# A change to a kernel

A Trainium2 kernel in raw Bass. Each change is traced through the code before it is run; then its result is given, and at the end why.

## The inputs

From the reference program:

~~~python
kernel_name = 'mk_gnn_preln_d4_gnn_r8_0593c1'
~~~

The reference program's inputs, by name, type and shape:

~~~text
x: float32 [6250, 128]
src: int32 [106250]
dst: int32 [106250]
edge_attr_128: float32 [106250, 128]
node_type_3: int32 [6250]
L0_gnn_global_context: float32 [64]
L0_gnn_Wk: float32 [3, 128, 128]
L0_gnn_Wq: float32 [3, 128, 128]
L0_gnn_Wv: float32 [3, 128, 128]
L0_gnn_rel_att: float32 [8, 16, 16]
L0_gnn_rel_msg: float32 [8, 16, 16]
L0_gnn_rel_pri: float32 [8]
L0_gnn_Wa: float32 [3, 128, 128]
L0_gnn_skip: float32 [3]
L0_gnn_ln_g: float32 [128]
L0_gnn_ln_b: float32 [128]
L0_gnn_film_w: float32 [64, 256]
L0_gnn_film_b: float32 [256]
L2_gnn_W_root: float32 [128, 128]
L2_gnn_b_root: float32 [128]
L2_gnn_W_msg: float32 [128, 128]
L2_gnn_W_src: float32 [128, 128]
L2_gnn_W_dst: float32 [128, 128]
L2_gnn_W_edge: float32 [128, 128]
L3_gnn_W_l: float32 [128, 128]
L3_gnn_b_l: float32 [128]
L3_gnn_W_r: float32 [128, 128]
L3_gnn_gamma: float32 [128]
L3_gnn_beta: float32 [128]
~~~

## The kernel

This version passes the check below. Parts that the changes do not touch are left out, as marked.

~~~python
import numpy as np
import concourse.bass as bass
from concourse import mybir
from contextlib import ExitStack
F32 = mybir.dt.float32
BF16 = mybir.dt.bfloat16
I32 = mybir.dt.int32
ALU = mybir.AluOpType
ACT = mybir.ActivationFunctionType
AX = mybir.AxisListType
P = 128
D = 128
# ... lines 13 to 18 left out
QUAD = 4
RING = 4
DEEP = 8
UNROLL = 8
BEHIND = 3
PIECE = 7
EARLY = 2
GROUP = 16
# ... lines 27 to 58 left out
def wait(eng, sem, value):
    if isinstance(value, int) and value <= 0:
        return
    eng.wait_ge(sem, value)
def build(nc, sz, a):
    NB, NS, T = sz.blocks, sz.slots, sz.tiles
    NQ, PARTS = sz.quads, sz.parts
    LIVE = sz.live
    ctx = ExitStack()
    with ctx:
        def sb(name, shape, dt=F32):
            return ctx.enter_context(nc.sbuf_tensor(name, shape, dt))
        def sem(name):
            return ctx.enter_context(nc.semaphore(name))
        def dram(name, shape, dt=F32):
            return nc.dram_tensor(name, shape, dt, kind="Internal").ap()
        tab2 = dram("tab2", (NS * P, 2 * D))
        tab1 = dram("tab1", (NS * P, D))
# ... lines 77 to 80 left out
        reld = dram("reld", (T, P), BF16)
# ... lines 82 to 84 left out
        X = sb("X", [P, NS, D])
        H = sb("H", [P, NS, D])
# ... lines 87 to 93 left out
        SCR = sb("SCR", [P, 3072])
        S = sb("S", [P, RING, QUAD, P])
        ST = sb("ST", [P, 2, QUAD, P])
# ... lines 97 to 101 left out
        ident = sb("ident", [P, P])
        iota = sb("iota", [P, P])
        MASK = sb("MASK", [P, NS, TYPES])
# ... lines 105 to 138 left out
        SRCM = MV[:, :, :, :].rearrange("p r j d -> p (r j d)")[:, 0:T]
        DSTM = MV[:, :, :, :].rearrange("p r j d -> p (r j d)")[:, T:T + sz.cols * (P + 1)].rearrange("p (c e) -> p c e", c=sz.cols)
        SRCALL = SRCM.bitcast(I32)
        RELALL = MV[:, :, :, :].rearrange("p r j d -> p (r j d)")[:, T:2 * T]
# ... lines 143 to 148 stand in the diff
        QD = [PB[1 + r][:, :].rearrange("p (j d) -> p j d", j=QUAD) for r in range(2)]
        HOP = PB[3][:, 3 * P:4 * P]
        ENDS = PB[3][0:1, 2 * P:4 * P]
        CARRIES = PB[3][:, 3 * P:3 * P + 2]
        BREAKS = PSA[:, :, :, :].rearrange("p r j d -> p (r j d)")[0:1, 0:PARTS * P]
        IOTAP = PB[0][:, 0:P]
        GATEP = PB[3][:, :].rearrange("p (j d) -> p j d", j=QUAD)
        dve_done = sem("dve_done")
        consts = sem("consts")
        def edge_sems(n):
# ... lines 159 to 165 stand in the diff
        reg_note = "computed on the chip from the tile's position, always in range"
        def at(i, u, d, ring=RING):
            v = u + d
            i = i + v // UNROLL if v // UNROLL else i
            v %= UNROLL
            return i * UNROLL + v, v % ring, i * (UNROLL // ring) + v // ring, v
        def valid(q):
            return not isinstance(q, int) or 0 <= q < NQ
        def live(q):
            return not isinstance(q, int) or 0 <= q < LIVE
# ... lines 176 to 179 left out
        def gathered_by(q, slot, turn):
            if not isinstance(q, int):
                return (turn + 1) * QUAD * 16
            return 16 * sum(position(k) < LIVE * QUAD for n in range(slot, q + 1, RING) for k in range(n * QUAD, n * QUAD + QUAD))
# ... lines 184 to 189 left out
        LAG = sz.part_iters + 1
# ... lines 191 to 221 left out
        TURNS_ALL = sz.turns
        per_iter = UNROLL // QUAD
        WTURNS_ALL, WLIVE = sz.whole_turns, sz.whole_live
# ... lines 225 to 232 left out
        def whole_turn(i, u, d):
            return turn_at(i, u, d, WTURNS_ALL)
# ... lines 235 to 362 left out
        ON_ACT = (NS, NS * 3 // 5, NS * 21 // 50)
# ... lines 364 to 514 left out
        def dve_proj(dve, n, plan=None):
            s = proj[n]
            dve.sem_inc(s["inputs"], 1)
            def copy(dst, src):
                return nc.vector.tensor_scalar(dst, src, 1.0, None, ALU.mult)
            def step(b, r):
# ... lines 521 to 536 left out
                if has_block(m) and n == 1:
                    dve.wait_ge(s["evacuated"], m + 1)
                    nc.vector.bn_stats(STATS[:, bass.ds(m, 1), :].rearrange("p o k -> p (o k)"),
                                       QT[:, bass.ds(m, 1), :].rearrange("p o d -> p (o d)")).then_inc(stats_taken, 1)
# ... lines 541 to 543 left out
                if has_block(m):
                    dve.wait_ge(s["multiplied"], m + 1)
                    ps = PB[2 + rm]
# ... lines 547 to 557 left out
                    copy(STG[:, rm, :], ps[:, 0:2 * D]).then_inc(s["evacuated"], 1)
            pairs(dve, step, 2 if n == 0 else 4, PLAN_LEAD if n == 0 else 2)
            dve.wait_ge(s["evacuated"], NS)
        def sp_tiles(sp, k):
# ... lines 562 to 564 left out
            rows = slice(k * GROUP, (k + 1) * GROUP)
            sp.dma_start(flagd.rearrange("t (c k) e -> k t c e", k=ROWS_OF)[k], STARTS[rows, :, :]).then_inc(tiles_stored, 16)
            sp.dma_start(reld.rearrange("(c h t g) e -> h g t c e", h=PER_COL, t=GROUP, g=sz.chunk)[k // sz.chunk, k % sz.chunk],
                         RELB[rows, :, :]).then_inc(tiles_stored, 16)
        def sp_proj(sp, n):
            s = proj[n]
            def step(b, r):
# ... lines 572 to 577 left out
                    sp.wait_ge(tiles_stored, STORES)
                    sp.dma_start(BROW[:, :], metad[0:1, :]).then_inc(rows_in, 16)
                sp.wait_ge(s["evacuated"], b + 1)
                sp.dma_start(tab2[bass.ds(b * P, P), :], STG[:, r, :]).then_inc(s["stored"][r], 16)
# ... lines 582 to 587 stand in the diff
        mv_loaded = [sem(f"mv_loaded{r}") for r in range(RING)]
# ... lines 589 to 595 stand in the diff
        mixed_out = sem("mixed_out")
        settled = {k: sem(k + "_gated") for k in ("dve_step", "spread_out", "rows_normed")}
        rows_stored = sem("rows_stored")
        sage = {k: sem(k + "_sage") for k in ("mean_put", "own_put", "sage_turned", "sage_copied", "sage_multiplied", "dve_step", "spread_out",
                                              "rows_normed", "gelu_out", "rows_final")}
        may_go = sem("may_go")
        MIX_STEPS = 4
        GATE_STEPS, GATE_USED, GATE_SPREAD, GATE_FACTORS = 9, 4, 7, 9
        SAGE_STEPS, SAGE_BIASED, SAGE_SPREAD, SAGE_FACTORS, SAGE_SCALED = 7, 1, 3, 5, 7
        rows_read = {0: scored["multiplied"], 2: ps[2]["agg_done"], 3: gated["multiplied"], 4: ps[4]["agg_done"]}
        PROD = SCR[:, 0:1024].rearrange("p (r j d) -> p r j d", r=2, j=QUAD)
        ABUF = SCR[:, 1024:1280].rearrange("p (r c) -> p r c", r=2)
        WMW = D + HEADS + 1
        WM = SCR[:, 1280:1280 + 2 * QUAD * WMW].rearrange("p (r j d) -> p r j d", r=2, j=QUAD)
        AE = SCR[:, 2400:2656].rearrange("p (r c) -> p r c", r=2)
        ATS = SCR[:, 2656:2912].rearrange("p (r e) -> p r e", r=2)
        LOH = SCR[:, 0:2048].bitcast(BF16).rearrange("p (r j c) -> p r j c", r=2 * RING, j=QUAD)
        HIH = SCR[:, 2048:2048 + RING * QUAD * NS].bitcast(BF16).rearrange("p (r j c) -> p r j c", r=2 * RING, j=QUAD)
        HN = SCR[:, 0:2 * D].rearrange("p (r d) -> p r d", r=2)
        HNT = SCR[:, 2 * D:4 * D].rearrange("p (r d) -> p r d", r=2)
        MIXED = SCR[:, 4 * D:8 * D].rearrange("p (r d) -> p r d", r=2)
        HC = LIVE * QUAD
        LO = FLG[:, 0:HC // 2].bitcast(BF16)
# ... lines 619 to 626 stand in the diff
        YB = SCR[:, 8 * D:10 * D].rearrange("p (r d) -> p r d", r=2)
        eps_col, minus_p = small[:, 14:15], small[:, 15:16]
        TS = MASK[:, :, :].rearrange("p b t -> p (b t)")[:, 0:32].rearrange("p (r k) -> p r k", r=2)
        ATP = PB[3][:, 0:P]
        AEP = PB[3][:, P:2 * P]
        HISTP = PB[2][:, 0:NS]
        def registers(eng, row, q, most):
            _, values = nc.values_load_multi_w_load_instructions(
                row[0:1, bass.ds(q * QUAD, QUAD)], engines=[eng.engine], min_val=0, max_val=most,
                skip_runtime_bounds_check_because=reg_note)
            return values
        def turn_block(eng, t, row=0):
            return nc.values_load(TURNS[0:1, bass.ds(row * P + t, 1)], engines=[eng.engine], min_val=0, max_val=NB if row == 0 else NB - 2,
                                  skip_runtime_bounds_check_because=reg_note)
        def whole_block(eng, t, row=0):
            return nc.values_load(WTURNS[0:1, bass.ds(row * (P // 2) + t, 1)], engines=[eng.engine], min_val=0,
                                  max_val=NB if row == 0 else NB - 2, skip_runtime_bounds_check_because=reg_note)
# ... lines 644 to 646 left out
        def line_of(tab, b):
            return tab[:, bass.ds(b, 1), :].rearrange("p o d -> p (o d)")
        def in_order(k):
            m, k = divmod(k, GROUP * sz.chunk)
            t, g = divmod(k, sz.chunk)
# ... lines 652 to 657 stand in the diff
        def pool_gathers(pool, n, rows, table):
            s = ps[n]
            ring = len(s["gathered"])
            for q in range(NQ if n == 0 else LIVE):
                slot, turn = q % ring, q // ring
                if n == 0 and all(position(k) >= LIVE * QUAD for k in range(q * QUAD, q * QUAD + QUAD)):
                    continue
                if turn:
                    pool.wait_ge(rows_read[n], q - ring + 1)
                    if n == 0:
                        pool.wait_ge(mv_stored[slot], turn * 16)
                    pool.sem_inc(may_go, 1)
                for j in range(QUAD):
                    k = q * QUAD + j if n == 0 else in_order(q * QUAD + j)
# ... lines 672 to 678 stand in the diff
        def _(pool):
            nc.gpsimd.memset(ident[:, :], 0.0).then_inc(consts, 1)
            pool.wait_ge(consts, 1)
            nc.gpsimd.affine_select(out=ident[:, :], in_=ident[:, :], compare_op=ALU.not_equal, fill=1.0,
# ... lines 683 to 688 left out
            nc.gpsimd.indirect_dma_start(
                out=DSTI, out_offset=None, in_=a["dst_pm"],
                in_offset=bass.IndirectOffsetOnAxis(ap=row_i[:, 0:1], axis=0)).then_inc(dst_loaded, 16)
            pool.wait_ge(planned, WINDOWS_KNOWN)
            pool.sem_inc(may_go, 1)
            for c in range(NC):
                for src, dst in ((a["src_win"], SRCW), (a["dst_win"], DSTW)):
                    nc.gpsimd.indirect_dma_start(
                        out=dst[:, c, :], out_offset=None, in_=src,
# ... lines 698 to 703 left out
                    nc.gpsimd.dma_start(flags[h:P - HEADS:HEADS, :, sz.span:sz.span + 1], starts[1:GROUP, :, 0:1]).then_inc(flags_in, 16)
                run = sz.chunk * GROUP
                if PARTS > 1:
                    nc.gpsimd.dma_start(LASTK[0:1, 1:PARTS], metad[2:3, run - 1:(PARTS - 1) * run:run]).then_inc(flags_in, 16)
# ... lines 708 to 714 stand in the diff
            nc.gpsimd.tensor_copy(REL[:, :], SCR[:, 0:T]).then_inc(reordered, 1)
            pool.wait_ge(planned, LAID_OUT)
            for c_ in range(NC):
                for src, dst in ((a["src_win"], SRCALL[:, c_ * P:(c_ + 1) * P]), (a["dst_win"], DSTM[:, c_, :].bitcast(I32))):
                    nc.gpsimd.indirect_dma_start(
# ... lines 720 to 728 stand in the diff
                slot = q % DEEP
                if q >= DEEP:
                    pool.wait_ge(ps[4]["agg_done"], q - DEEP + 1)
                    pool.sem_inc(may_go, 1)
                for j in range(QUAD):
                    k = q * QUAD + j
                    nc.gpsimd.indirect_dma_start(
                        out=whole_rows(q, j), out_offset=None, in_=tab1,
                        in_offset=bass.IndirectOffsetOnAxis(ap=SRCALL[:, k:k + 1], axis=0),
                    ).then_inc(ps[4]["gathered"][slot], 16)
        def sp_mixed(sp):
            def store(t, r):
                sp.wait_ge(mixed["staged"], t + 1)
                sp.sem_inc(may_go, 1)
                wait(sp, mixed_out, t * 16)
                sp.sem_inc(may_go, 1)
                b = turn_block(sp, t)
                sp.dma_start(tab2[bass.ds(b * P, P), :], MIXED[:, r, :]).then_inc(mixed_out, 16)
            for r in range(2):
                store(r, r)
            for t in range(2, TURNS_ALL // 2 * 2):
                store(t, t % 2)
            if TURNS_ALL % 2:
                store(TURNS_ALL - 1, 0)
        def sp_edge_rows(sp):
            def step(i, u):
                q, slot, turn, v = at(i, u, 0)
# ... lines 756 to 765 stand in the diff
                    sp.wait_ge(ps[3]["agg_done"], LIVE)
                    sp.sem_inc(may_go, 1)
                    sp.dma_start(BROWW, wholed).then_inc(rows_in, 16)
                due_now = turn_at(i, u, 10)
                if due_now:
# ... lines 771 to 779 stand in the diff
                wait(sp, out_stored, t * 16)
# ... lines 781 to 787 stand in the diff
            def row(q, slot):
                wait(sp, scored["st_made"], q - RING + 1)
                sp.sem_inc(may_go, 1)
                sp.dma_start(RELROW0[:, slot, :], relt.rearrange("(q r) e -> q (r e)", r=QUAD)[bass.ds(q, 1), :]
                             .to_broadcast([P, QUAD * P])).then_inc(row_loaded[slot], 16)
            def step(i, u, scores, messages):
                q, slot, _, _ = at(i, u, EARLY)
                if scores and valid(q):
                    row(q, slot)
                q, slot, turn, _ = at(i - LAG, u, 0)
                if messages and valid(q):
                    sp.wait_ge(mv_stored[slot], (turn + 1) * 16)
                    sp.sem_inc(may_go, 1)
                    wait(sp, weighted["weighted"], q - RING + 1)
                    sp.sem_inc(may_go, 1)
                    sp.dma_start(MV[:, slot, :, :].rearrange("p j d -> p (j d)"),
                                 mvd[bass.ds(q, 1), :, :].rearrange("o p f -> (o p) f")).then_inc(mv_loaded[slot], 16)
                q, slot, turn, _ = at(i, u, 0)
                if scores and valid(q):
                    sp.wait_ge(s["gathered"][slot], gathered_by(q, slot, turn))
                    sp.sem_inc(may_go, 1)
                    sp.dma_start(mvd[bass.ds(q, 1), :, :].rearrange("o p (j d) -> (o p) j d", j=QUAD),
                                 G2[:, slot, :, D:2 * D]).then_inc(mv_stored[slot], 16)
            def step_and_store(i, u, scores, messages):
                step(i, u, scores, messages)
                if i * UNROLL + u == LATE_FROM + WHOLE_STORED_AT:
                    sp.wait_ge(planned, LAID_OUT)
                    sp.sem_inc(may_go, 1)
# ... lines 816 to 824 left out
        def _(sp):
# ... lines 826 to 836 left out
            with nc.allow_non_contiguous_dma(reason="columns of a few words"):
                for dst, src in loads:
                    sp.dma_start(dst, src).then_inc(w_loaded, 16)
                sp.dma_start(X[:, :, :], a["x"].rearrange("(b p) d -> p b d", p=P)).then_inc(x_loaded, 16)
# ... lines 841 to 848 left out
            sp.wait_ge(ps[1]["rows_added"], T)
# ... lines 850 to 857 left out
            table, half_act = tab1.rearrange("(b p) d -> p b d", p=P), ON_ACT[2] // 2
            for some in (slice(0, half_act), slice(ON_ACT[2], NS), slice(half_act, ON_ACT[2])):
# ... lines 860 to 863 left out
                sp.dma_start(table[:, some, :], H[:, some, :]).then_inc(table_out, 16)
# ... lines 865 to 876 left out
            sp.wait_ge(mixed_out, 16 * TURNS_ALL)
# ... lines 878 to 885 left out
            sp.dma_start(a["out"][last * P:sz.nodes, :], X[0:sz.nodes - last * P, last, :]).then_inc(out_stored, 16)
            sp.wait_ge(out_stored, 16 * (WTURNS_ALL + 1))
        def pe_agg(pe, n, q, slot, par, rhs, width, banks=None, depth=2):
            s = ps[n]
# ... lines 890 to 894 left out
        def pe_sage(pe, i, u):
            now = whole_turn(i, u, 2)
            if now:
                t, r = now
                pe.wait_ge(sage["mean_put"], t + 1)
# ... lines 900 to 906 stand in the diff
            if now:
                t, r = now
                pe.wait_ge(sage["sage_copied"], t + 1)
                nc.tensor.matmul(SAGEP[r], TURNED[:, r, 0, :], W[:, 0:D], start=True, stop=False)
                nc.tensor.matmul(SAGEP[r], TURNED[:, r, 1, :], W[:, D:2 * D], start=False, stop=True
                                 ).then_inc(sage["sage_multiplied"], 1)
        def pe_mean(pe):
            def step(i, u):
                q, slot, turn, v = at(i, u, 0)
                pe_sage(pe, i, u)
                if q < WLIVE:
                    _, deep, round_, _ = at(i, u, 0, DEEP)
                    pe.wait_ge(ps[4]["gathered"][deep], (round_ + 1) * 64)
# ... lines 920 to 930 left out
        def pe_degree(pe):
            s, t_ = ps[2], mixed
            def step(i, u, hist):
                q, slot, turn, v = at(i, u, 0)
                now = early_turn(i, u, 3, hist)
                if now:
# ... lines 937 to 939 left out
                    nc.tensor.transpose(PB[1][:, r * P:(r + 1) * P], HN[:, r, :], ident[:, :]).then_inc(t_["turned"], 1)
                now = early_turn(i, u, 4, hist)
                if now:
# ... lines 943 to 945 left out
                    own = PB[2 + r][:, 3 * D:4 * D]
                    nc.tensor.matmul(PB[2 + r][:, :], HNT[:, r, :], W[:, 0:4 * D], start=True, stop=False, skip_group_check=True)
                    nc.tensor.matmul(own, ident[:, :], HN[:, r, :], start=False, stop=False, skip_group_check=True)
                    nc.tensor.matmul(own, ident[:, :], ROWS[:, 0, :], start=False, stop=True, skip_group_check=True
                                     ).then_inc(t_["multiplied"], 1)
# ... lines 951 to 972 left out
                _, deep, round_, _ = at(i, u, 0, DEEP)
                pe.wait_ge(s["gathered"][deep], (round_ + 1) * 64)
# ... lines 975 to 977 left out
        def _(pe):
# ... lines 979 to 1009 left out
            def step(i, u, scores, messages):
                q, slot, turn, v = at(i, u, -1)
                if scores and valid(q):
                    pe.wait_ge(s["st_made"], q + 1)
                    wait(pe, s["multiplied"], q - 1)
# ... lines 1015 to 1019 left out
                q, slot, turn, v = at(i, u, -3)
                if scores and valid(q) and v % 4 == 3:
# ... lines 1022 to 1026 left out
                    nc.tensor.transpose(ATP, ABUF[:, (v // 4) % 2, :], ident[:, :]).then_inc(s["grp_turned"], 1)
                q, slot, turn, v = at(i - LAG, u, 0)
                if isinstance(i, int) and i in hooks[1:] and u == 4:
                    pe.wait_ge(rescaled, hooks.index(i))
                if messages and valid(q) and v % 4 == 0:
# ... lines 1032 to 1038 left out
                    nc.tensor.transpose(AEP, ATS[:, (v // 4) % 2, :], ident[:, :]).then_inc(w["grp_turned"], 1)
                q, slot, turn, v = at(i - LAG, u, -3)
# ... lines 1041 to 1047 left out
                if isinstance(i, int) and i == LAG - 1 and u == UNROLL - 1:
                    for n in range(2):
                        hop(*((BRKC[:, n * PARTS + k:n * PARTS + k + 1], ident[:, :], BREAKS[:, k * P:(k + 1) * P]) for k in range(PARTS)))
# ... lines 1051 to 1053 left out
            pe.wait_ge(mixed["settled"], TURNS_ALL)
            pe.wait_ge(rows_in, 16 * (1 + PARTS))
            s = gated
            def step(i, u):
                q, slot, turn, v = at(i, u, 0)
                if live(q):
                    blocks = registers(pe, BROW, q, NB)
                    pe.wait_ge(ea_loaded[slot], (turn + 1) * 64)
                    wait(pe, s["gate_done"], 2 * (q - 1))
                    for j in range(QUAD):
                        nc.tensor.matmul(QD[v % 2][:, j, :], EA[:, slot, j, :], W[:, 4 * D:5 * D], start=j == 0, stop=False,
                                         skip_group_check=True)
                    pe.wait_ge(s["st_made"], q + 1)
                    for j in range(QUAD):
# ... lines 1068 to 1075 stand in the diff
                    pe.wait_ge(s["multiplied"], q + 1)
                    pe_agg(pe, 3, q, slot, v % 2, lambda j: RHS[:, v % 2, j, :], 2 * D)
            steps(pe, step, 1)
            pe.wait_ge(w_next, 16 * 12)
# ... lines 1080 to 1082 left out
        def _(act):
# ... lines 1084 to 1089 left out
            def normalise(src, dst, func):
# ... lines 1091 to 1093 left out
                for b in range(ON_ACT[turn_no[0] - 1]):
                    nc.scalar.activation(dst[:, b, :], src[:, b, :], func, bias=st1[:, b:b + 1],
                                         scale=st2[:, b:b + 1]).then_inc(normed, 1)
            def turn_root(s, i, u, d, every, nth, turns=TURNS_ALL):
                now = turn_at(i, u, d, turns)
                if now:
                    t, r = now
                    act.wait_ge(s["dve_step"], t * every + nth)
                    nc.scalar.activation(TS[:, r, 8:9], TS[:, r, 7:8], ACT.Sqrt, bias=eps_col).then_inc(s["spread_out"], 1)
            def act_degree(act):
                t_ = mixed
                def step(i, u, hist):
                    now = early_turn(i, u, 5, hist)
                    if now:
                        t, r = now
                        act.wait_ge(t_["multiplied"], t + 1)
                        act.sem_inc(may_go, 1)
                        if not isinstance(t, int) or t >= 2:
                            act.wait_ge(mixed_out, (t - 1) * 16)
                            act.sem_inc(may_go, 1)
                        nc.scalar.copy(line_of(QT, turn_block(act, t)), PB[2 + r][:, 2 * D:3 * D])
                        nc.scalar.copy(MIXED[:, r, :], PB[2 + r][:, 0:2 * D]).then_inc(t_["staged"], 1)
                    now = early_turn(i, u, 3, hist)
                    if now:
                        t, r = now
                        act.wait_ge(t_["turned"], t + 1)
                        wait(act, t_["multiplied"], t - 1)
                        nc.scalar.copy(HNT[:, r, :], PB[1][:, r * P:(r + 1) * P]).then_inc(t_["copied"], 1)
                    now = early_turn(i, u, 2, hist)
                    if now:
                        t, r = now
                        act.wait_ge(t_["factors"], t * 2 + 2)
                        act.sem_inc(may_go, 1)
                        if not isinstance(t, int) or t >= 2:
                            act.wait_ge(t_["multiplied"], t - 1)
                            act.sem_inc(may_go, 1)
                        nc.scalar.activation(HN[:, r, :], line_of(X, turn_block(act, t)), ACT.Relu, bias=TS[:, r, 9:10],
                                             scale=TS[:, r, 8:9]).then_inc(t_["rows_normed"], 1)
                    now = early_turn(i, u, 0, hist)
                    if now:
                        t, r = now
                        act.wait_ge(t_["dve_step"], t * MIX_STEPS + MIX_STEPS)
                        nc.scalar.activation(TS[:, r, 8:9], TS[:, r, 7:8], ACT.Sqrt, bias=eps_col).then_inc(t_["spread_out"], 1)
# ... lines 1137 to 1142 left out
            for k in range(2):
                nc.scalar.copy(W3[:, :, k * D:(k + 1) * D], PB[1 + k][:, 0:3 * D].rearrange("p (t d) -> p t d", t=3)).then_inc(w_made, 1)
# ... lines 1145 to 1147 left out
            def norm_row(b):
                line = lambda tab: tab[:, bass.ds(b, 1), 0:D].rearrange("p o d -> p (o d)")
                nc.scalar.activation(line(H), line(X), ACT.Relu, bias=st1[:, bass.ds(b, 1)],
                                     scale=st2[:, bass.ds(b, 1)]).then_inc(normed, 1)
# ... lines 1152 to 1164 left out
            def step(i, u, scores, messages):
                q, slot, turn, v = at(i - LAG, u, -1)
                if messages and valid(q) and v % 4 == 0:
                    act.wait_ge(w["grp_turned"], group_of(i - LAG, u, -1) + 1)
                    wait(act, w["weighted"], q - QUAD)
                    nc.scalar.copy(AE[:, (v // 4) % 2, :], AEP).then_inc(w["grp_copied"], 1)
                q, slot, turn, v = at(i - LAG, u, -2)
                if messages and valid(q):
                    wait(act, ps[1]["agg_done"], q - 1)
# ... lines 1174 to 1177 left out
                q, slot, turn, v = at(i, u, 0)
                if scores and valid(q):
                    act.wait_ge(row_loaded[slot], (turn + 1) * 16)
                    far = RELROW0[:, slot, :]
                    nc.scalar.activation(far, far, ACT.Square, bias=minus_p).then_inc(s["far_known"], 1)
                    wait(act, s["q_spread"], q - 1)
                    act.wait_ge(s["far_known"], q + 1)
                    nc.scalar.activation(ST[:, v % 2, :, :].rearrange("p j e -> p (j e)"), far, ACT.Relu, bias=1.0, scale=-1.0
                                         ).then_inc(s["st_made"], 1)
                q, slot, turn, v = at(i, u, -3)
                if scores and valid(q) and v % 4 == 3:
                    g = group_of(i, u, -3)
                    act.wait_ge(s["grp_turned"], g + 1)
                    nc.scalar.copy(ring_group(g), ATP).then_inc(s["grp_copied"], 1)
                q, slot, turn, v = at(i - LAG, u, 0)
                if messages and valid(q) and v % 4 == 0:
                    g = group_of(i - LAG, u, 0)
                    wait(act, w["grp_turned"], g - 1)
                    nc.scalar.copy(ATS[:, (v // 4) % 2, :], ring_group(g)).then_inc(w["grp_staged"], 1)
            layer0_steps(act, step, exponentials)
            root(ALPHA2)
            act_proj(act, 1)
            normalise(QT, QT, ACT.Identity)
            normalise(X, H, ACT.Relu)
            act.wait_ge(turns_in, 32)
# ... lines 1203 to 1213 stand in the diff
                if live(q):
                    act.wait_ge(s["pre_done"], q + 1)
                    wait(act, ps[3]["agg_done"], q - 1)
                    nc.scalar.activation(RHS[:, v % 2, :, D:2 * D], QD[v % 2], ACT.Sigmoid).then_inc(s["gate_done"], 1)
                    wait(act, s["multiplied"], q)
# ... lines 1219 to 1226 stand in the diff
                    t, r = now
                    act.wait_ge(settled["dve_step"], t * GATE_STEPS + GATE_FACTORS)
# ... lines 1229 to 1235 stand in the diff
            act.wait_ge(settled["rows_normed"], TURNS_ALL)
            s = sage
            act.wait_ge(turns_in, 32)
            def step(i, u):
                now = whole_turn(i, u, 2)
                if now:
                    t, r = now
                    act.wait_ge(s["sage_turned"], t + 1)
                    wait(act, s["sage_multiplied"], t - 1)
                    nc.scalar.copy(TURNED[:, r, :, :].rearrange("p k d -> p (k d)"), PB[1][:, 0:2 * P]).then_inc(s["sage_copied"], 1)
                turn_root(s, i, u, 4, SAGE_STEPS, SAGE_SPREAD, WTURNS_ALL)
                now = whole_turn(i, u, 5)
                if now:
                    t, r = now
                    act.wait_ge(s["dve_step"], t * SAGE_STEPS + SAGE_FACTORS)
                    nc.scalar.activation(YB[:, r, :], YB[:, r, :], ACT.Identity, bias=TS[:, r, 9:10],
                                         scale=TS[:, r, 8:9]).then_inc(s["rows_normed"], 1)
                now = whole_turn(i, u, 6)
                if now:
# ... lines 1255 to 1266 stand in the diff
                q, slot, turn, v = at(i, u, 0)
                n = shared_at(q, SHARED_ADD)
                if n is not None:
                    row = line_of(acc3, shared(dve, 0, n))
                    dve.wait_ge(shared_done, n + 1)
                    dve.wait_ge(ps[4]["rows_added"], (q - BEHIND) * QUAD)
                    wait(dve, shared_added, n)
                    nc.vector.tensor_tensor(row, row, SHAREDP[n % 2], ALU.add).then_inc(shared_added, 1)
                qa, aslot, _, _ = at(i, u, -BEHIND)
# ... lines 1276 to 1293 left out
            dve.wait_ge(ps[4]["rows_added"], WLIVE * QUAD)
        def degree(dve, c_, onehot, row_adder, stats, factors, out_known):
            t_ = mixed
            def step(i, u, hist):
                q, slot, turn, v = at(i, u, -BEHIND)
                add = row_adder(2, acc3, D, q, slot, banks=PSQ)
                q, slot, turn, v = at(i, u, 0)
# ... lines 1301 to 1363 left out
        def _(dve):
# ... lines 1365 to 1375 left out
            def row_adder(n, acc, width, q, par, on=True, banks=PSA):
# ... lines 1377 to 1380 left out
                def add(j):
                    rows = acc[:, bass.ds(blocks[j], 1), :].rearrange("p o d -> p (o d)")
# ... lines 1383 to 1795 left out
            def step(i, u, scores, messages):
                q, slot, turn, v = at(i - LAG, u, -4)
# ... lines 1798 to 1804 left out
                q, slot, turn, v = at(i, u, -2)
# ... lines 1806 to 1810 left out
                    v_.tensor_tensor(PROD[:, v % 2, :, :], G2[:, slot, :, 0:D], QD[v % 2], ALU.mult).then_inc(s["multiplied"], 1)
# ... lines 1812 to 1842 left out
            dve.wait_ge(ps[1]["rows_added"], T)
# ... lines 1844 to 1886 left out
            def mix_stats(s, t, r):
                b = turn_block(dve, t)
                both, x_row = line_of(acc2, b), line_of(X, b)
                c_ = TurnChain(s, t * MIX_STEPS)
                c_(v_.scalar_tensor_tensor(x_row, both[:, 0:D], OUTDEG[:, bass.ds(b, 1)], x_row, ALU.mult, ALU.add))
                dve.sem_inc(may_go, 1)
                c_(v_.tensor_scalar(both, both, 0.0, None, ALU.mult))
                dve.sem_inc(may_go, 1)
                turn_stats(c_, mixed, x_row, r)
            degree(dve, c, onehot, row_adder, mix_stats, mix_factors, out_known)
            s, s_ = gated, settled
            def chain(t, done):
                return TurnChain(s_["dve_step"], t * GATE_STEPS + done)
            def step(i, u):
                q, slot, turn, v = at(i, u, 0)
                if live(q):
                    onehot(3, q, slot)
# ... lines 1904 to 1910 stand in the diff
                    add(j)
                now = turn_at(i, u, 4)
                if now:
                    t, r = now
                    turn_factors(chain(t, GATE_SPREAD), s_, t, r)
                    dve.sem_inc(may_go, 1)
                now = turn_at(i, u, 0)
                if now:
                    t, r = now
                    both = line_of(acc2, turn_block(dve, t))
                    c_ = chain(t, 0)
                    wait(dve, ps[3]["rows_added"], tiles_by(t, 0))
                    c_(v_.tensor_scalar(both[:, D:2 * D], both[:, D:2 * D], 1e-6, None, ALU.max))
                    dve.sem_inc(may_go, 1)
                    c_(v_.reciprocal(both[:, D:2 * D], both[:, D:2 * D]))
                now = turn_at(i, u, 1)
                if now:
# ... lines 1928 to 1932 left out
                    wait(dve, ps[3]["rows_added"], tiles_by(t, QUAD))
# ... lines 1934 to 1936 left out
                if now:
# ... lines 1938 to 1941 left out
                    wait(dve, ps[3]["rows_added"], tiles_by(t, 2 * QUAD))
                    c_(v_.tensor_scalar(used, used, 0.0, None, ALU.mult))
                    dve.sem_inc(may_go, 1)
                    turn_stats(c_, s_, line_of(X, b), r)
            steps(dve, step, after(4))
            dve.wait_ge(ps[3]["rows_added"], LIVE * QUAD)
            s_ = sage
            def sage_rows(i, u):
                now = whole_turn(i, u, 7)
                if now:
# ... lines 1952 to 1955 left out
                    v_.tensor_tensor(line_of(X, b), line_of(X, b), YB[:, r, :], ALU.add).then_inc(s_["rows_final"], 1)
# ... lines 1957 to 1969 left out
                if now:
                    t, r = now
                    c_ = TurnChain(s_["dve_step"], t * SAGE_STEPS)
                    dve.wait_ge(s_["sage_multiplied"], t + 1)
# ... lines 1974 to 1977 left out
                if now:
                    t, r = now
                    wait(dve, s_["sage_turned"], t - 1)
# ... lines 1981 to 1989 left out
def kernel(x, src, dst, edge_attr_128, node_type_3, **w):
# ... lines 1991 to 1995 left out
    rows = sz.slots * P
# ... lines 1997 to 2001 left out
    def windows(v, value, before=0):
# ... lines 2003 to 2034 left out
~~~

## The check

Each version is built for the chip and then run in the instruction-level simulator with its race detector on. The run must end, and the outputs must be finite and agree with the reference within bounds. A version can fail by a data race, a semaphore race, a deadlock, NaN or inf, wrong values, a read of memory that it has not written, or a refusal by the build. The simulator fills memory that was never written with NaN and refuses most reads of bytes that still belong to an earlier tile.

## Change 1, to the kernel above

~~~diff
--- before.py
+++ after.py
@@ -143,6 +143,10 @@
         RHS = FLG[:, 0:2 * QUAD * 2 * D].rearrange("p (r j d) -> p r j d", r=2, j=QUAD)
         G2 = G[:, :].rearrange("p (r j d) -> p r j d", r=RING, j=QUAD)
         G1 = G[:, :].rearrange("p (r j d) -> p r j d", r=DEEP, j=QUAD)
+        HF = H[:, :, :].rearrange("p b d -> p (b d)")
+        half_ring = RING * QUAD * 2 * D
+        G2FAR = HF[:, 0:half_ring].rearrange("p (r j d) -> p r j d", r=RING, j=QUAD)
+        STAGED = HF[:, half_ring:half_ring + 2 * D].rearrange("p (r d) -> p r d", r=2)
         PSA = ctx.enter_context(nc.psum_tensor("PSA", [P, 2, QUAD, 2 * D], F32))
         PB = [ctx.enter_context(nc.psum_tensor(f"PB{i}", [P, 512], F32)) for i in range(4)]
         PSQ = PSA[:, :, :, :].rearrange("p r j d -> p (r j d)").rearrange("p (r j d) -> p r j d", r=BEHIND + 1, j=QUAD)
@@ -159,7 +163,7 @@
             s = {"onehot_ready": sem(f"onehot_ready_{n}")} if n != "scores" else {}
             if n != "scores":
                 s |= {k: sem(f"{k}_{n}") for k in ("agg_done", "rows_added")}
-            if n != "messages":
+            if n not in ("messages", "gated"):
                 s["gathered"] = [sem(f"gathered{r}_{n}") for r in range(DEEP if n in ("degree", "mean") else RING)]
             return s
         block = ctx.enter_context(nc.Block())
@@ -582,6 +586,9 @@
             pairs(sp, step, 0, PLAN_LEAD)
         names = ("scores", "messages", "degree", "gated", "mean")
         ps = [edge_sems(n) for n in names]
+        ps[3]["gathered"] = ps[2]["gathered"]
+        GATHERED_BEFORE = [len(range(r, LIVE, DEEP)) for r in range(DEEP)]
+        ROWS_BEFORE = NQ // RING
         scored = {k: sem(k + "_scores") for k in ("far_known", "st_made", "q_spread", "multiplied", "reduced", "grp_turned", "grp_copied")}
         row_loaded = [sem(f"row_loaded{r}_scores") for r in range(RING)]
         mv_stored = [sem(f"mv_stored{r}") for r in range(RING)]
@@ -589,7 +596,6 @@
         weighted = {k: sem(k + "_messages") for k in ("grp_staged", "grp_turned", "grp_copied", "prob_put", "weighted")}
         hist_ready = sem("hist_ready")
         gated = {k: sem(k + "_gated") for k in ("far_known", "st_made", "pre_done", "gate_done", "multiplied")}
-        rel_loaded = [sem(f"rel_loaded{r}") for r in range(2)]
         ea_loaded = [sem(f"ea_loaded{r}") for r in range(RING)]
         mixed = {k: sem(k + "_degree") for k in ("dve_step", "factors", "spread_out", "rows_normed", "turned", "copied", "multiplied", "staged",
                                                  "settled")}
@@ -619,8 +625,7 @@
         HI = FLG[:, HC // 2:HC].bitcast(BF16)
         SRCPM = FLG[:, HC:2 * HC].bitcast(I32)
         SRCTMP = FLG[:, 2 * HC:3 * HC].bitcast(I32)
-        RELROW = SCR[:, 0:512].bitcast(BF16).rearrange("p (r e) -> p r e", r=2)
-        FAR = SCR[:, 512:1024]
+        RELROW = SCR[:, 0:1024].bitcast(BF16).rearrange("p (r e) -> p r e", r=RING)
         EA = SCR[:, 1024:3072].rearrange("p (r j e) -> p r j e", r=RING, j=QUAD)
         MEANS = SCR[:, 0:4 * D].rearrange("p (r k d) -> p r k d", r=2, k=2)
         TURNED = SCR[:, 4 * D:8 * D].rearrange("p (r k d) -> p r k d", r=2, k=2)
@@ -652,6 +657,8 @@
             return m * GROUP * sz.chunk + g * GROUP + t
         def ordered(v):
             return v.rearrange("o (m g t) -> o m t g", m=PARTS, t=GROUP)
+        def gated_rows(slot):
+            return G2[:, slot, :, :] if slot < RING else G2FAR[:, slot - RING, :, :]
         def whole_rows(q, j):
             k = q * QUAD + j
             return QT[:, k, :] if k < NB else G1[:, q % DEEP, j, :]
@@ -672,7 +679,7 @@
                     if n == 0 and position(k) >= LIVE * QUAD:
                         continue
                     nc.gpsimd.indirect_dma_start(
-                        out=rows[:, slot, j, :], out_offset=None, in_=table,
+                        out=rows(slot)[:, j, :], out_offset=None, in_=table,
                         in_offset=bass.IndirectOffsetOnAxis(ap=SRC[:, k:k + 1], axis=0),
                     ).then_inc(s["gathered"][slot], 16)
         @block.gpsimd
@@ -708,7 +715,7 @@
             nc.gpsimd.memset(ACCR[:, 0:LATE], 0.0).then_inc(acc_cleared, 1)
             for r in range(2):
                 pool.wait_ge(proj[0]["stored"][r], 16 * NS // 2)
-            pool_gathers(pool, 0, G2, tab2)
+            pool_gathers(pool, 0, lambda slot: G2[:, slot, :, :], tab2)
             pool.wait_ge(ps[1]["rows_added"], T)
             nc.gpsimd.tensor_copy(SCR[:, 0:T].rearrange("p (m t g) -> p m t g", m=PARTS, t=GROUP), ordered(REL[:, :])).then_inc(reordered, 1)
             pool.wait_ge(reordered, 1)
@@ -720,9 +727,9 @@
                         out=dst, out_offset=None, in_=src,
                         in_offset=bass.IndirectOffsetOnAxis(ap=wIw[:, c_:c_ + 1], axis=0)).then_inc(windows_in, 16)
             pool.wait_ge(table_out, 48)
-            pool_gathers(pool, 2, G1, tab1)
+            pool_gathers(pool, 2, lambda slot: G1[:, slot, :, :], tab1)
             pool.wait_ge(mixed_out, 16 * TURNS_ALL)
-            pool_gathers(pool, 3, G2, tab2)
+            pool_gathers(pool, 3, gated_rows, tab2)
             pool.wait_ge(rows_stored, 16 * TURNS_ALL)
             pool.wait_ge(planned, WINDOWS_CAST + len(SOME))
             for q in range(WLIVE):
@@ -756,10 +763,10 @@
                 if live(q):
                     wait(sp, gated["pre_done"], q - RING + 1)
                     sp.sem_inc(may_go, 1)
-                    wait(sp, gated["far_known"], q - 1)
+                    wait(sp, gated["st_made"], q - RING + 1)
                     sp.sem_inc(may_go, 1)
-                    sp.dma_start(RELROW[:, v % 2, :], reld.rearrange("(q r) e -> q (r e)", r=QUAD)[bass.ds(q, 1), :]
-                                 .to_broadcast([P, QUAD * P])).then_inc(rel_loaded[v % 2], 16)
+                    sp.dma_start(RELROW[:, slot, :], reld.rearrange("(q r) e -> q (r e)", r=QUAD)[bass.ds(q, 1), :]
+                                 .to_broadcast([P, QUAD * P])).then_inc(row_loaded[slot], 16)
                     for j, first in enumerate(registers(sp, SROW, q, sz.edge_end)):
                         sp.dma_start(EA[:, slot, j, :], a["ea_t"][:, bass.ds(first, P)]).then_inc(ea_loaded[slot], 16)
                 if q == LIVE + 6:
@@ -771,9 +778,14 @@
                     t, r = due_now
                     sp.wait_ge(settled["rows_normed"], t + 1)
                     b = turn_block(sp, t)
-                    sp.dma_start(tab1[bass.ds(b * P, P), :], line_of(H, b)).then_inc(rows_stored, 16)
+                    sp.dma_start(tab1[bass.ds(b * P, P), :], STAGED[:, r, :]).then_inc(rows_stored, 16)
             steps(sp, step, after(10))
         def sp_results(sp):
+            def own(t):
+                wait(sp, sage["sage_turned"], t - 1)
+                sp.sem_inc(may_go, 1)
+                b = whole_block(sp, t)
+                sp.dma_start(MEANS[:, t % 2, 1, :], tab1[bass.ds(b * P, P), :]).then_inc(sage["own_put"], 16)
             def store(t):
                 sp.wait_ge(sage["rows_final"], t + 1)
                 sp.sem_inc(may_go, 1)
@@ -781,7 +793,12 @@
                 sp.sem_inc(may_go, 1)
                 b = whole_block(sp, t, 1)
                 sp.dma_start(a["out"][bass.ds(b * P, P), :], line_of(X, b)).then_inc(out_stored, 16)
+            sp.wait_ge(rows_stored, 16 * TURNS_ALL)
+            for t in range(2):
+                own(t)
             for t in range(WTURNS_ALL):
+                if t + 2 < WTURNS_ALL:
+                    own(t + 2)
                 store(t)
         def sp_layer0(sp):
             s = ps[0]
@@ -900,7 +917,7 @@
                 wait(pe, sage["sage_copied"], t)
                 if t:
                     pe.wait_ge(sage["dve_step"], (t - 1) * SAGE_STEPS + SAGE_BIASED)
-                pe.wait_ge(sage["own_put"], t + 1)
+                pe.wait_ge(sage["own_put"], (t + 1) * 16)
                 nc.tensor.transpose(PB[1][:, 0:P], MEANS[:, r, 0, :], ident[:, :])
                 nc.tensor.transpose(PB[1][:, P:2 * P], MEANS[:, r, 1, :], ident[:, :]).then_inc(sage["sage_turned"], 1)
             now = whole_turn(i, u, 3)
@@ -1068,8 +1085,9 @@
                         nc.tensor.matmul(QD[v % 2][:, j, :], ST[:, v % 2, j, :],
                                          QT[:, bass.ds(blocks[j], 1), :].rearrange("p o d -> p (o d)"), start=False, stop=False,
                                          skip_group_check=True)
-                    pe.wait_ge(ps[3]["gathered"][slot], (turn + 1) * 64)
-                    nc.tensor.matmul(QD[v % 2], ident[:, :], G2[:, slot, :, 0:D], start=False, stop=True,
+                    _, deep, round_, _ = at(i, u, 0, DEEP)
+                    pe.wait_ge(ps[3]["gathered"][deep], (GATHERED_BEFORE[deep] + round_ + 1) * 64)
+                    nc.tensor.matmul(QD[v % 2], ident[:, :], gated_rows(deep)[:, :, 0:D], start=False, stop=True,
                                      skip_group_check=True).then_inc(s["pre_done"], 1)
                 q, slot, turn, v = at(i, u, -1)
                 if live(q):
@@ -1203,11 +1221,12 @@
             act_degree(act)
             s = gated
             def spread_rows(q, turn, v):
-                act.wait_ge(rel_loaded[v % 2], (turn + 1) * 16)
-                nc.scalar.activation(FAR, RELROW[:, v % 2, :], ACT.Square, bias=minus_p).then_inc(s["far_known"], 1)
+                act.wait_ge(row_loaded[q % RING], (ROWS_BEFORE + turn + 1) * 16)
+                far = RELROW[:, q % RING, :]
+                nc.scalar.activation(far, far, ACT.Square, bias=minus_p).then_inc(s["far_known"], 1)
                 wait(act, s["pre_done"], q - 1)
                 act.wait_ge(s["far_known"], q + 1)
-                nc.scalar.activation(ST[:, v % 2, :, :].rearrange("p j e -> p (j e)"), FAR, ACT.Relu, bias=1.0, scale=-1.0
+                nc.scalar.activation(ST[:, v % 2, :, :].rearrange("p j e -> p (j e)"), far, ACT.Relu, bias=1.0, scale=-1.0
                                      ).then_inc(s["st_made"], 1)
             def step(i, u):
                 q, slot, turn, v = at(i, u, -1)
@@ -1219,8 +1238,7 @@
                     nc.scalar.activation(GATEP, QD[v % 2], ACT.Sigmoid).then_inc(s["gate_done"], 1)
                 q, slot, turn, v = at(i, u, 1)
                 if live(q):
-                    wait(act, s["st_made"], q)
-                    spread_rows(q, at(i, u, 1, 2)[2], v)
+                    spread_rows(q, turn, v)
                 turn_root(settled, i, u, 3, GATE_STEPS, GATE_SPREAD)
                 now = turn_at(i, u, 4)
                 if now:
@@ -1229,7 +1247,7 @@
                     wait(act, rows_stored, t * 16)
                     act.sem_inc(may_go, 1)
                     b = turn_block(act, t)
-                    nc.scalar.activation(line_of(H, b), line_of(X, b), ACT.Relu, bias=TS[:, r, 9:10],
+                    nc.scalar.activation(STAGED[:, r, :], line_of(X, b), ACT.Relu, bias=TS[:, r, 9:10],
                                          scale=TS[:, r, 8:9]).then_inc(settled["rows_normed"], 1)
             spread_rows(0, 0, 0)
             steps(act, step, after(4))
@@ -1255,12 +1273,6 @@
                     t, r = now
                     act.wait_ge(s["dve_step"], t * SAGE_STEPS + SAGE_SCALED)
                     nc.scalar.activation(YB[:, r, :], YB[:, r, :], ACT.Gelu).then_inc(s["gelu_out"], 1)
-                now = whole_turn(i, u, 1)
-                if now:
-                    t, r = now
-                    wait(act, s["sage_turned"], t - 1)
-                    act.sem_inc(may_go, 1)
-                    nc.scalar.copy(MEANS[:, r, 1, :], line_of(H, whole_block(act, t))).then_inc(s["own_put"], 1)
             steps(act, step, whole_after(6), sz.whole_iters)
         def mean(dve, onehot, row_adder, more):
             def step(i, u):
@@ -1904,7 +1916,7 @@
                 q, slot, turn, v = at(i, u, -1)
                 if live(q):
                     dve.wait_ge(s["gate_done"], 2 * q + 2)
-                    v_.tensor_tensor(RHS[:, v % 2, :, 0:D], G2[:, slot, :, D:2 * D], GATEP, ALU.mult).then_inc(s["multiplied"], 1)
+                    v_.tensor_tensor(RHS[:, v % 2, :, 0:D], gated_rows(q % DEEP)[:, :, D:2 * D], GATEP, ALU.mult).then_inc(s["multiplied"], 1)
                 q, slot, turn, v = at(i, u, -2)
                 add = row_adder(3, acc2, 2 * D, q, v % 2)
                 for j in range(QUAD):
~~~

### Trace

1. The hunks in order.
 - Views: `G2FAR` = H floats 0:4096, `STAGED` = H floats 4096:4352.
 - `edge_sems`: "gated" makes no `gathered` of its own.
 - `ps[3]["gathered"] = ps[2]["gathered"]`, with `GATHERED_BEFORE` and `ROWS_BEFORE` as offsets.
 - `rel_loaded` is gone.
 - `RELROW` grows to SCR 0:1024, four slots; `FAR` is gone.
 - `gated_rows(slot)` is new; `pool_gathers` takes a callable; the gated gathers use a ring of 8.
 - SP edge rows: new waits, and `row_loaded[slot]` is reused. The tab1 store reads `STAGED`.
 - `sp_results`: `own(t)` loads the own rows from tab1 by DMA into `MEANS[:, t % 2, 1, :]`, incrementing `own_put` by 16.
 - PE: `own_put` is awaited at `(t + 1) * 16`; the gathered waits are rebased.
 - ACT: `spread_rows` works in place, one `st_made` wait is dropped, the output goes to `STAGED`, and the own-row copy is removed.
 - DVE: reads `gated_rows(q % DEEP)`.

2. Views. 4 × 4 × 256 = 4096 floats is 32 blocks of H, and STAGED is blocks 32 and 33, so NS must be at least 34. NS is not printed. No SBUF is added. `gated_rows(deep)[:, :, 0:D]` is [128, 4, 128], 512 fp32 columns, one bank. `slot < RING` needs a Python integer: in the PE `deep` is `v % ring`, an integer. The DVE passes `q % DEEP`, and the body of `steps` is left out. The same step style in `pe_mean` tests `q < WLIVE`, which points to unrolled steps without proving it.

3. Gathered counts. The degree phase gathers for q in `range(LIVE)` with ring 8, four DMAs of 16 each, so slot r ends at 64 × `len(range(r, LIVE, 8))`, which is 64 × `GATHERED_BEFORE[r]`. Gated q=0: deep 0, round 0, one more 64. q=9 (i=1, u=1): deep 1, round 1, two more. These match. All four increments of a slot are awaited together, and a slot's next gathers wait on `rows_read[3]` at q-7, meaning quad q-8 was multiplied. `multiplied` follows `gate_done`, which follows `pre_done`, so both readers of the slot are done. Closed.

4. Is H still being read when G2FAR is first gathered? The pool executed `pool.wait_ge(table_out, 48)` before the degree gathers, which covers the three stores from H. It then waited for all of `mixed_out`. The printed later readers of H, the ACT own-row copy and the tab1 store, are both replaced. Closed for the printed lines.

5. Row counts. Layer 0 loads RELROW0 for every q below NQ through `row_loaded[slot]`. T splits as PARTS × GROUP × chunk (`ordered`), so it is a multiple of 16 and NQ a multiple of 4; each slot received NQ/4 loads, equal to `ROWS_BEFORE`. Gated q=0 awaits one more and q=8 (turn 2) three more. Before load q, SP waits `st_made` ≥ q-3, so quad q-4 is finished with the slot. At most one load per slot is in flight. Closed.

6. In-place `far`. Square writes and Relu reads under `act.wait_ge(s["far_known"], q + 1)`. The dropped `st_made` wait protected the single FAR; adjacent quads now use different slots. bf16 rounds large squares, but 0 gives 1, 1 gives 0 and larger ones give 0. ST reuse still has `wait(act, s["pre_done"], q - 1)`. Closed.

7. RELROW slots 2 and 3 lie on MIXED, SCR 512:1024. SP runs `sp.wait_ge(mixed_out, 16 * TURNS_ALL)` after the mixed stores; the call to `sp_edge_rows` is in a left-out range, and the printed order suggests that it follows. The old EA loads into SCR needed that region free as well. Nothing is found here.

8. STAGED. ACT waits `rows_stored` ≥ 16t before writing turn t, and SP stores t only after `rows_normed` ≥ t+1. So store t is issued only when store t-1 has landed. The counts of `rows_stored` are serialized.

9. `own(t)`. Is tab1 complete? `sp.wait_ge(rows_stored, 16 * TURNS_ALL)` precedes the first load. Slot reuse: own(t) waits `sage_turned` ≥ t-1, so transpose t-2 has read the slot. own(2) is issued before store(0) and needs `sage_turned` ≥ 1, which needs own(0) only. No cycle.

10. Does each `own_put` threshold identify its load? First trips: own(0) has `wait(..., -1)`, which returns without waiting. own(1) has `wait(..., 0)`, which also returns. Both DMAs are issued with only `may_go` increments and a register load between them, into SCR 128:256 and 384:512. Each adds 16 to the one semaphore `own_put`. PE at t=0 executes `pe.wait_ge(sage["own_put"], 16)`. With both loads in flight, 16 can be reached by all of load 1, or by a mixture, while load 0 is still partly missing. `nc.tensor.transpose(PB[1][:, P:2 * P], MEANS[:, r, 1, :], ...)` may then read unlanded bytes.

11. Could the SP queue order them? The Trainium skill's DMA page states that completion is not FIFO per issuing engine, and that two DMAs in flight sharing one semaphore let an earlier threshold pass too soon; it asks for one semaphore per in-flight slot. Could another PE wait cover it? The waits before the transposes are `mean_put`, `sage_copied` and the biased `dve_step`; none depends on own(0) landing. SP itself never waits on `own_put`.

12. Middle trip, t=5: own(5) needs `sage_turned` ≥ 4, so transposes 0 to 3 are done, which implies `own_put` ≥ 64. Own(4) may still be in flight when own(5) is issued, and PE's wait for 80 is open to increments of either. At the last turn only one load may remain, but the earlier overlap stands. The other stores avoid this: `mixed_out` and `out_stored` wait for t × 16 before issuing t, and the proj stores use `s["stored"][r]`. The removed ACT copy incremented by 1 in order on a single engine, so the old count had no such overlap.

13. Remaining: do the own loads overwrite RELROW slots 0 and 1 too early? They wait for all `rows_stored`, which follows the last `rows_normed` on ACT's in-order queue; the schedule in `turn_at` is left out, so the exact distance is unseen. The DVE mean rows wait for `ps[3]["rows_added"]` ≥ LIVE × QUAD. TURNED follows through `sage_turned`. No printed fault.

14. Weighing. The gathered and row rebasing, the in-place rows and the use of H hold on the printed lines. The shared `own_put` is present from the first two loads, on every build, since nothing can separate them. It is a wait that different increments can meet, with the stale MEANS read only as its possible consequence. The forecast is a semaphore race in the last phase; the unseen NS and `steps` leave a small chance of a build failure.

Verdict before the run: it fails with a semaphore race (chance of passing: 9 in 100).

### Result

The version failed with a semaphore race.

~~~text
SemaphoreRace: PE (I-50586) waits for semaphore $240 own_put_sage >= 16, which can be met by SP (I-22301) (incremented it to 16) and also by SP (I-22312) (incremented it to 32): on hardware the wait may pass after either.
~~~

## Trying a fix

Step 10 found it: I-22301 is likely `own(0)`, I-22312 `own(1)`, and PE's I-50586 the t=0 wait for 16 on semaphore $240. Each `MEANS` slot needs its own semaphore, counted per use; `sage_turned` already orders loads t-2 and t.

~~~diff
--- before.py
+++ after.py
@@ -603,6 +603,7 @@
         settled = {k: sem(k + "_gated") for k in ("dve_step", "spread_out", "rows_normed")}
         rows_stored = sem("rows_stored")
-        sage = {k: sem(k + "_sage") for k in ("mean_put", "own_put", "sage_turned", "sage_copied", "sage_multiplied", "dve_step", "spread_out",
+        sage = {k: sem(k + "_sage") for k in ("mean_put", "sage_turned", "sage_copied", "sage_multiplied", "dve_step", "spread_out",
                                               "rows_normed", "gelu_out", "rows_final")}
+        sage["own_put"] = [sem(f"own_put{r}_sage") for r in range(2)]
         may_go = sem("may_go")
         MIX_STEPS = 4
@@ -786,5 +787,5 @@
                 sp.sem_inc(may_go, 1)
                 b = whole_block(sp, t)
-                sp.dma_start(MEANS[:, t % 2, 1, :], tab1[bass.ds(b * P, P), :]).then_inc(sage["own_put"], 16)
+                sp.dma_start(MEANS[:, t % 2, 1, :], tab1[bass.ds(b * P, P), :]).then_inc(sage["own_put"][t % 2], 16)
             def store(t):
                 sp.wait_ge(sage["rows_final"], t + 1)
@@ -918,5 +919,5 @@
                 if t:
                     pe.wait_ge(sage["dve_step"], (t - 1) * SAGE_STEPS + SAGE_BIASED)
-                pe.wait_ge(sage["own_put"], (t + 1) * 16)
+                pe.wait_ge(sage["own_put"][r], (t // 2 + 1) * 16)
                 nc.tensor.transpose(PB[1][:, 0:P], MEANS[:, r, 0, :], ident[:, :])
                 nc.tensor.transpose(PB[1][:, P:2 * P], MEANS[:, r, 1, :], ident[:, :]).then_inc(sage["sage_turned"], 1)
~~~

Load t adds to semaphore t % 2 only, and it is issued after transpose t-2, which waited for that slot's previous count. Turns 0 and 1 wait for 16, turns 2 and 3 for 32. One semaphore is added, fewer than the change removed. The risks are that `t` is not a Python integer or `r` is not its parity in the unseen `turn_at`, and a second fault hidden by the first. Passing is likely. Chance of passing: 85 in 100.

The patched version passed the check.

The pass confirms that the reported race is gone and that the index `r` and the count from `t // 2` build and run; no chip ran the patched version. The patch cures the fault: both own-row loads may still be in flight together, and no part of the change is given up. The forecast's risks about `t` and `r` rested on the left-out `turn_at`. For the check, no other place needed mending. The change's other hunks were not tested singly.

## Why change 1 failed

A counted wait identifies a load only if no later load's increment is left unordered with both the wait and the increments it counts. The DMA page of the Trainium skill asks for one semaphore per in-flight slot, because the early increments of a later DMA can fill the count meant for an earlier one. Before the change, ACT's copies on one in-order engine gave that order. On a chip the transpose could read unlanded rows; wrong output on a chip was not run.

The trace in hindsight. Steps 10 and 11 decided it, and their account of the empty first guards and of PE's other waits holds. One sentence of step 7 is false: EA is SCR 1024:3072, so the old EA loads did not need 512:1024 free; it was the old `FAR = SCR[:, 512:1024]` that lay on MIXED. The forecast does not rest on it. Steps 2, 7 and 13 rested on left-out lines: NS, the body of `steps`, the place of the `sp_edge_rows` call and `turn_at`. The patched version keeps those hunks unchanged, so the doubts about space, integer slots and the G2FAR and RELROW reuse are settled for the check, not for a chip.

To carry over. When an engine's in-order copy is replaced by prefetched DMAs, check whether a wait for one load can be met by the increments of a later load on the same semaphore, starting with the first trips where the reuse guard is zero or negative. If it can, order the later load after that wait or after the loads that it counts, or give it another semaphore. Loads that one wait counts together may share a semaphore, as the four gathers of a slot do here.
